# A change to a kernel

A Trainium2 kernel in Tile for eight cores. Each change is traced through the code before it is run; then its result is given, and at the end why.

## The reference

~~~python
import numpy as np
import jax
import jax.numpy as jnp
def _softmax(x, axis=-1):
    return jax.nn.softmax(x, axis=axis)
def _gelu(x):
    return jax.nn.gelu(x, approximate=True)
def _silu(x):
    return jax.nn.silu(x)
def _sigmoid(x):
    return jax.nn.sigmoid(x)
def _layernorm(x, axis=-1, eps=1e-05):
    m = jnp.mean(x, axis=axis, keepdims=True)
    v = jnp.var(x, axis=axis, keepdims=True)
    return (x - m) / jnp.sqrt(v + eps)
def _scatter_add(tgt, idx, src, axis=0):
    return tgt.at[idx].add(src)
def _segment_sum(src, seg, n):
    return jax.ops.segment_sum(src, seg, n)
kernel_name = 'mk_adj_preln_d1_adj_r2_5b83a6'
def setup_float32(seed: int=0):
    np.random.seed(seed)
    _w = jnp.asarray
    def _rec_inputs():
        import jax
        import jax.numpy as jnp
        _gk = jax.random.key(0)
        x = 0.0001732 + 1 * jax.random.normal(jax.random.fold_in(_gk, 1), (5120, 64), jnp.float32)
        _a = jax.random.bernoulli(jax.random.fold_in(_gk, 2), 0.000390625, (5120, 5120))
        _af = _a.astype(jnp.float32)
        _af = _af * jax.random.uniform(jax.random.fold_in(_gk, 3), (5120, 5120), jnp.float32, 0.05, 0.02)
        adj = _af
        return (x, adj)
    x, adj = _rec_inputs()
    def _L0_gnn_setup():
        import jax, jax.numpy as jnp
        import numpy as np
        N_USERS = 2048
        N_ITEMS = 3072
        EMB = 64
        LN_EPS = 1e-05
        key = jax.random.key(0)
        ks = jax.random.split(key, 10)
        N = N_USERS + N_ITEMS
        ego = jax.random.normal(ks[0], (N, EMB), jnp.float32)
        adj = (jax.random.uniform(ks[1], (N, N), jnp.float32) < 0.01).astype(jnp.float32) * 0.02
        xav = float(np.sqrt(6.0 / (EMB + EMB)))
        W_u = jax.random.uniform(ks[2], (EMB, EMB), jnp.float32, -xav, xav)
        W_i = jax.random.uniform(ks[3], (EMB, EMB), jnp.float32, -xav, xav)
        diag_u = jax.random.uniform(ks[4], (N_USERS,), jnp.float32, 0.99, 1.01)
        diag_i = jax.random.uniform(ks[5], (N_ITEMS,), jnp.float32, 0.99, 1.01)
        par_u = jax.random.uniform(ks[6], (2,), jnp.float32, 0.0, 0.99)
        par_i = jax.random.uniform(ks[7], (2,), jnp.float32, 0.0, 0.99)
        ln_gamma = jnp.ones((EMB,), jnp.float32)
        ln_beta = jnp.zeros((EMB,), jnp.float32)
        return {'ego_embeddings': ego, 'adj': adj, 'W_u': W_u, 'diag_u': diag_u, 'par_u': par_u, 'W_i': W_i, 'diag_i': diag_i, 'par_i': par_i, 'ln_gamma': ln_gamma, 'ln_beta': ln_beta}
    _L0_gnn_all = _L0_gnn_setup()
    _L0_gnn_in = {k: v for k, v in _L0_gnn_all.items() if k in ('W_u', 'diag_u', 'par_u', 'W_i', 'diag_i', 'par_i', 'ln_gamma', 'ln_beta')}
    del _L0_gnn_all
    return {'x': x, 'adj': adj, 'L0_gnn_W_u': _L0_gnn_in['W_u'], 'L0_gnn_diag_u': _L0_gnn_in['diag_u'], 'L0_gnn_par_u': _L0_gnn_in['par_u'], 'L0_gnn_W_i': _L0_gnn_in['W_i'], 'L0_gnn_diag_i': _L0_gnn_in['diag_i'], 'L0_gnn_par_i': _L0_gnn_in['par_i'], 'L0_gnn_ln_gamma': _L0_gnn_in['ln_gamma'], 'L0_gnn_ln_beta': _L0_gnn_in['ln_beta']}
def reference_float32(x, adj, L0_gnn_W_u, L0_gnn_diag_u, L0_gnn_par_u, L0_gnn_W_i, L0_gnn_diag_i, L0_gnn_par_i, L0_gnn_ln_gamma, L0_gnn_ln_beta):
    import jax
    import jax.numpy as jnp
    def _L0_gnn_ref(ego_embeddings, adj, W_u, diag_u, par_u, W_i, diag_i, par_i, ln_gamma, ln_beta):
        import jax, jax.numpy as jnp
        import numpy as np
        N_USERS = 2048
        N_ITEMS = 3072
        EMB = 64
        LN_EPS = 1e-05
        nu = diag_u.shape[0]
        res = ego_embeddings
        ego_u = ego_embeddings[:nu]
        ego_i = ego_embeddings[nu:]
        u = par_u[0] * par_u[1] * (diag_u[:, None] * ego_u @ W_u) + ego_u
        i = par_i[0] * par_i[1] * (diag_i[:, None] * ego_i @ W_i) + ego_i
        e = jnp.concatenate([u, i], axis=0)
        h = adj @ (adj.T @ e)
        mu = jnp.mean(h, axis=-1, keepdims=True)
        var = jnp.var(h, axis=-1, keepdims=True)
        out = (h - mu) * jax.lax.rsqrt(var + LN_EPS) * ln_gamma + ln_beta + res
        return out
    h = jnp.maximum(_layernorm(x, axis=-1), 0.0)
    x = x + _L0_gnn_ref(h, adj, L0_gnn_W_u, L0_gnn_diag_u, L0_gnn_par_u, L0_gnn_W_i, L0_gnn_diag_i, L0_gnn_par_i, L0_gnn_ln_gamma, L0_gnn_ln_beta)
    return x
_drawn_inputs = setup_float32
def setup_float32(seed=0):
    import zlib
    import numpy as np
    out = dict(_drawn_inputs(seed))
    spreads = {'L0_gnn_ln_gamma': (1.0, 0.2), 'L0_gnn_ln_beta': (0.0, 0.1)}
    factors = {'L0_gnn_diag_u': 8.0, 'L0_gnn_W_i': 4.257, 'L0_gnn_diag_i': 8.0}
    for name, (base, spread) in spreads.items():
        noise = np.random.default_rng([zlib.crc32(name.encode()), seed]).standard_normal(out[name].shape)
        drawn = base * np.exp(spread * noise) if base else spread * noise
        out[name] = jnp.asarray(drawn.astype(out[name].dtype))
    for name, factor in factors.items():
        out[name] = (out[name] * factor).astype(out[name].dtype)
    return out
def setup_inputs():
    return {k: jnp.asarray(v).astype(jnp.bfloat16) for k, v in setup_float32(0).items()}
def reference(**inputs):
    out = reference_float32(**{k: v.astype(jnp.float32) for k, v in inputs.items()})
    return jax.tree.map(lambda v: v.astype(jnp.bfloat16), out)
~~~

## The kernel

This version passes the check below.

~~~python
import concourse.bass as bass
import concourse.tile as tile
from concourse import mybir
from concourse.masks import make_identity
F32 = mybir.dt.float32
BF = mybir.dt.bfloat16
ALU = mybir.AluOpType
ACTF = mybir.ActivationFunctionType
EPS = 1e-5
GROUP = [list(range(8))]
GCOLS = [(0, 384), (384, 256)]
def input_shard_spec():
    every = ("core_a", "core_b", "hbm")
    return {"adj": (None, every), "x": (every, None)}
def kernel(tc, ins, outs):
    nc = tc.nc
    x, adj, out = ins["x"], ins["adj"], outs[0]
    pid = nc.partition_id()
    with tc.sbuf_pool(name="sb", bufs=1) as sp, tc.psum_pool(name="ps", bufs=1) as pp:
        X = sp.tile([128, 5, 64], BF, name="X")
        nc.sync.dma_start(out=X[:], in_=x[:, :].rearrange("(p m) f -> p m f", p=128))
        adjv = adj[:, :].rearrange("(d p m) c -> p d m c", d=8, p=128)
        A = [[None] * 8 for _ in GCOLS]
        for g, (c0, cw) in enumerate(GCOLS):
            for d in range(8):
                A[g][d] = sp.tile([128, 5, cw], BF, name=f"A{g}_{d}")
                nc.sync.dma_start(out=A[g][d][:], in_=adjv[:, d, :, c0:c0 + cw])
        Wr = sp.tile([128, 64], BF, name="Wr")
        Ws = sp.tile([128, 64], BF, name="Ws")
        par = sp.tile([128, 2], BF, name="par")
        aa = sp.tile([128, 1], F32, name="aa")
        DU = sp.tile([128, 8, 5], BF, name="DU")
        DI = sp.tile([128, 8, 5], BF, name="DI")
        gam = sp.tile([128, 64], BF, name="gam")
        bet = sp.tile([128, 64], BF, name="bet")
        warm = sp.tile([128, 1], F32, name="warm")
        nc.vector.memset(DU[:], 0.0)
        nc.vector.memset(DI[:], 0.0)
        nc.vector.memset(warm[:], 1.0)
        epsb = sp.tile([128, 1], F32, name="epsb")
        nc.vector.memset(epsb[:], EPS)
        nc.scalar.activation(warm[:], warm[:], ACTF.Sqrt)
        for i, s in enumerate("ui"):
            nc.scalar.dma_start(out=Wr[64 * i:64 * i + 64, :], in_=ins[f"L0_gnn_W_{s}"][:, :])
            nc.scalar.dma_start(out=par[64 * i:64 * i + 64, :], in_=ins[f"L0_gnn_par_{s}"][:].partition_broadcast(64))
        du, di = ins["L0_gnn_diag_u"], ins["L0_gnn_diag_i"]
        nc.scalar.dma_start(out=DU[:, 0:3, :], in_=du[0:1920].rearrange("(d p m) -> p d m", d=3, p=128))
        nc.scalar.dma_start(out=DU[0:25, 3, :], in_=du[1920:2045].rearrange("(p m) -> p m", m=5))
        nc.scalar.dma_start(out=DU[25:26, 3, 0:3], in_=du[2045:2048].unsqueeze(0))
        nc.scalar.dma_start(out=DI[25:26, 3, 3:5], in_=di[0:2].unsqueeze(0))
        nc.scalar.dma_start(out=DI[26:128, 3, :], in_=di[2:512].rearrange("(p m) -> p m", m=5))
        nc.scalar.dma_start(out=DI[:, 4:8, :], in_=di[512:3072].rearrange("(d p m) -> p d m", d=4, p=128))
        nc.scalar.dma_start(out=gam[:], in_=ins["L0_gnn_ln_gamma"][:].partition_broadcast(128))
        nc.scalar.dma_start(out=bet[:], in_=ins["L0_gnn_ln_beta"][:].partition_broadcast(128))
        idf = sp.tile([128, 128], F32, name="idf")
        ident = sp.tile([128, 128], BF, name="ident")
        make_identity(nc, idf[:])
        nc.gpsimd.tensor_copy(ident[:], idf[:])
        sel = sp.tile([128, 4, 4, 32], BF, name="sel")
        for b2 in range(2):
            for s in range(2):
                src = ident[:, 64 * b2:64 * b2 + 64].rearrange("p (j s) -> p s j", s=2)[:, s, :]
                nc.gpsimd.tensor_copy(sel[:, 2 * b2 + s, :, :], src.unsqueeze(1).broadcast_to([128, 4, 32]))
        def bank(tag, dt=F32, bufs=1):
            return pp.tile([128, 512 if dt == F32 else 1024], dt, name=tag, tag=tag, bufs=bufs)
        E = sp.tile([128, 8, 320], BF, name="E")
        sendA = sp.tile([128, 8, 192], BF, name="sendA")
        sendB = sp.tile([128, 8, 128], BF, name="sendB")
        RA = sp.tile([128, 8, 192], BF, name="RA")
        RB = sp.tile([128, 8, 128], BF, name="RB")
        FA = sp.tile([128, 8, 192], BF, name="FA")
        FB = sp.tile([128, 8, 128], BF, name="FB")
        with tc.collective(replica_groups=GROUP, shared_outs=[E[:], RA[:], RB[:], FA[:], FB[:]], sems=5) as cc:
            st = sp.tile([128, 5, 6], F32, name="st")
            mm, dd, vv, rs, nb, es = [sp.tile([128, 5], F32, name=f"s{i}") for i in range(6)]
            h0 = sp.tile([128, 5, 64], BF, name="h0")
            dh = sp.tile([128, 5, 2, 64], BF, name="dh")
            dhT = sp.tile([128, 5, 128], BF, name="dhT")
            e = sp.tile([128, 320], BF, name="e")
            V = nc.vector
            for m in range(5):
                V.bn_stats(st[:, m, :], X[:, m, :])
            V.tensor_tensor(dd[:], st[:, :, 1], st[:, :, 4], op=ALU.subtract)
            V.scalar_tensor_tensor(vv[:], st[:, :, 2], 64 * EPS, st[:, :, 5], op0=ALU.add, op1=ALU.add)
            V.scalar_tensor_tensor(dd[:], dd[:], 16.0, dd[:], op0=ALU.mult, op1=ALU.mult)
            V.tensor_tensor(vv[:], vv[:], dd[:], op=ALU.add)
            V.reciprocal(vv[:], vv[:])
            nc.scalar.activation(rs[:], vv[:], ACTF.Sqrt, scale=64.0)
            V.tensor_tensor(mm[:], st[:, :, 1], st[:, :, 4], op=ALU.add)
            V.scalar_tensor_tensor(nb[:], mm[:], -0.5, rs[:], op0=ALU.mult, op1=ALU.mult)
            for m in range(5):
                if m < 3:
                    nc.scalar.activation(h0[:, m, :], X[:, m, :], ACTF.Relu, bias=nb[:, m:m + 1], scale=rs[:, m:m + 1])
                else:
                    V.tensor_scalar(h0[:, m, :], X[:, m, :], rs[:, m:m + 1], nb[:, m:m + 1], op0=ALU.mult, op1=ALU.add)
            V.tensor_scalar(h0[:, 3:5, :], h0[:, 3:5, :], 0.0, None, op0=ALU.max)
            for i, (eng, DD) in enumerate([(nc.vector, DU), (nc.gpsimd, DI)]):
                eng.tensor_tensor(dh[:, :, i, :], h0[:], DD[:, bass.ds(pid, 1), :].rearrange("p a m -> p (a m)").unsqueeze(2)
                                  .broadcast_to([128, 5, 64]), op=ALU.mult)
            V.tensor_tensor(aa[:], par[:, 0:1], par[:, 1:2], op=ALU.mult)
            V.tensor_scalar(Ws[:], Wr[:], aa[:, 0:1], None, op0=ALU.mult)
            tp = bank("tr", BF, 2)
            for m in range(5):
                nc.tensor.transpose(tp[:, 128 * m:128 * m + 128], dh[:, m, :, :].rearrange("p a f -> p (a f)"), ident[:])
            V.tensor_copy(dhT[:].rearrange("p a f -> p (a f)"), tp[:, 0:640])
            ep = bank("H0")
            nc.tensor.matmul(ep[:, 0:320], lhsT=ident[:], rhs=h0[:].rearrange("p a f -> p (a f)"), start=True, stop=False,
                             skip_group_check=True)
            for m in range(5):
                nc.tensor.matmul(ep[:, 64 * m:64 * m + 64], lhsT=dhT[:, m, :], rhs=Ws[:], start=False, stop=True,
                                 skip_group_check=True)
            epv = ep[:, 0:320].rearrange("p (m f) -> p m f", m=5)
            V.tensor_reduce(out=es[:], in_=epv, axis=mybir.AxisListType.X, op=ALU.add)
            V.scalar_tensor_tensor(e[:].rearrange("p (m f) -> p m f", m=5), es[:].unsqueeze(2).broadcast_to([128, 5, 64]),
                                   -1.0 / 64, epv, op0=ALU.mult, op1=ALU.add)
            inc = cc.remote_dma_broadcast_einops(E[:], e[:], remote_sem=cc.sems[0], repeat="R p f -> S p R f")
            cc.wait_inc(cc.sems[0], inc, acquire=[E[:]])
            base = sp.tile([128, 5, 64], F32, name="base")
            nc.gpsimd.tensor_tensor(base[:], X[:], h0[:], op=ALU.add)
            nc.gpsimd.tensor_tensor(base[:], base[:], bet[:].unsqueeze(1).broadcast_to([128, 5, 64]), op=ALU.add)
            DT = [sp.tile([128, cw // 64, 32, 64], BF, name=f"DT{g}") for g, (c0, cw) in enumerate(GCOLS)]
            AN = [sp.tile([128, 8, cw // 128, 128], BF, name=f"AN{g}") for g, (c0, cw) in enumerate(GCOLS)]
            TS = sp.tile([128, 5, 64], BF, name="TS")
            TQ = sp.tile([128, 5, 4, 64], BF, name="TQ")
            H = None
            for g, (c0, cw) in enumerate(GCOLS):
                nblk = cw // 128
                blk0 = c0 // 128
                dper = 2 if nblk == 3 else 4
                TP = bank("TP")
                tp = None
                for d in range(8):
                    V.transpose(
                        DT[g][:].bitcast(F32)[:, :, 4 * d:4 * d + 4, :].rearrange("p b m i -> p m b i"),
                        A[g][d][:].bitcast(F32)[:, 1:5, :].rearrange("p m (b j) -> p m b j", j=32))
                    if d % dper == 0:
                        tp = bank("tr", BF, 2)
                    for k in range(nblk):
                        sl = ((d % dper) * nblk + k) * 128
                        nc.tensor.transpose(tp[:, sl:sl + 128], A[g][d][:, 0, 128 * k:128 * k + 128], ident[:])
                    if d % dper == dper - 1:
                        nc.scalar.copy(AN[g][:, d - dper + 1:d + 1, :, :].rearrange("p d k r -> p (d k r)"),
                                       tp[:, 0:dper * nblk * 128])
                for d in range(8):
                    for m in range(5):
                        for k in range(nblk):
                            nc.tensor.matmul(TP[:, 64 * k:64 * k + 64], lhsT=A[g][d][:, m, 128 * k:128 * k + 128],
                                             rhs=E[:, d, 64 * m:64 * m + 64], start=(d == 0 and m == 0 and k == 0),
                                             stop=(d == 7 and m == 4), skip_group_check=True)
                nc.scalar.copy(TS[:, blk0:blk0 + nblk, :].rearrange("p k f -> p (k f)"), TP[:, 0:64 * nblk])
                for k in range(nblk):
                    q4 = bank("tr", F32, 2)
                    for cb in range(4):
                        nc.tensor.matmul(q4[:, 64 * cb:64 * cb + 64], lhsT=sel[:, cb, :, :].rearrange("p q j -> p (q j)"),
                                         rhs=TS[:, blk0 + k, :], start=True, stop=True)
                    dst = TQ[:, blk0 + k, :, :].rearrange("p c f -> p (c f)")
                    if k % 2 == 0:
                        nc.scalar.copy(dst, q4[:, 0:256])
                    else:
                        V.tensor_copy(dst, q4[:, 0:256])
                if H is None:
                    H = [bank(f"H{q}") for q in range(4)]
                    HN = bank("HN")
                for d in range(8):
                    for k in range(nblk):
                        nc.tensor.matmul(HN[:, 64 * d:64 * d + 64], lhsT=AN[g][:, d, k, :], rhs=TS[:, blk0 + k, :],
                                         start=(g == 0 and d == 0 and k == 0), stop=(g == 1 and k == nblk - 1),
                                         skip_group_check=True)
                for w in range(2):
                    for k in range(nblk):
                        for b2 in range(2):
                            for s in range(2):
                                for h in range(2):
                                    for q in range(4):
                                        mv = DT[g][32 * q:32 * q + 32, 2 * k + b2, :, :].rearrange(
                                            "p (d w h) (i s) -> p w h s d i", d=8, w=2, s=2)[:, w, h, s]
                                        nc.tensor.matmul(
                                            H[q][64 * h:64 * h + 64, 256 * w:256 * w + 256],
                                            lhsT=TQ[32 * q:32 * q + 32, blk0 + k, 2 * b2 + s, :], rhs=mv,
                                            start=(g == 0 and w + k + b2 + s == 0),
                                            stop=(g == 1 and k == nblk - 1 and b2 + s == 2), skip_group_check=True)
            V.tensor_copy(sendA[:, :, 128:192], HN[:].rearrange("p (d f) -> p d f", d=8))
            FP = []
            for w, (snd, rcv) in enumerate([(sendA, RA), (sendB, RB)]):
                for q in range(4):
                    src = H[q][:, 256 * w:256 * w + 256].rearrange("p (d i) -> p d i", d=8)
                    dst = snd[:, :, 32 * q:32 * q + 32]
                    if q % 2 == 0:
                        V.tensor_copy(dst, src)
                    else:
                        nc.scalar.copy(dst, src)
                inc = cc.remote_dma_broadcast_einops(rcv[:], snd[:], remote_sem=cc.sems[1 + w], rearrange="R p S f -> S p R f")
                cc.wait_inc(cc.sems[1 + w], inc, acquire=[rcv[:]])
            for w, rcv in enumerate([RA, RB]):
                F = bank("tr", F32, 2)
                n = 3 - w
                for r in range(8):
                    if w == 0:
                        nc.tensor.matmul(F[:, 0:64], lhsT=ident[:], rhs=rcv[:, r, 128:192], start=(r == 0), stop=(r == 7),
                                         skip_group_check=True)
                    nc.tensor.matmul(F[:, 64 * n - 128:64 * n], lhsT=rcv[:, r, 0:128], rhs=ident[:], start=(r == 0 and w == 1),
                                     stop=(r == 7), skip_group_check=True)
                FP.append(F)
            for w, Fin in enumerate([FA, FB]):
                n = 3 - w
                F = FP[w][:, 0:64 * n].rearrange("p (m f) -> p m f", f=64)
                sq = sp.tile([128, n, 6], F32, name=f"sq{w}")
                v2 = sp.tile([128, n, 2], F32, name=f"v2{w}")
                r2 = sp.tile([128, n], F32, name=f"r2{w}")
                yn = sp.tile([128, n, 64], F32, name=f"yn{w}")
                Y = sp.tile([128, n * 64], BF, name=f"Y{w}")
                for m in range(n):
                    V.bn_stats(sq[:, m, :], F[:, m, :])
                for m in range(n):
                    V.bn_aggr(v2[:, m, :], sq[:, m, :])
                nc.scalar.activation(r2[:], v2[:, :, 1], ACTF.Sqrt, bias=epsb[:, 0:1])
                V.reciprocal(r2[:], r2[:])
                for m in range(n):
                    V.scalar_tensor_tensor(yn[:, m, :], F[:, m, :], r2[:, m:m + 1], gam[:], op0=ALU.mult, op1=ALU.mult)
                V.tensor_tensor(Y[:].rearrange("p (m f) -> p m f", f=64), yn[:], base[:, 3 * w:3 * w + n, :], op=ALU.add)
                inc = cc.remote_dma_broadcast_einops(Fin[:], Y[:], remote_sem=cc.sems[3 + w], repeat="R p f -> S p R f")
                cc.wait_inc(cc.sems[3 + w], inc, acquire=[Fin[:]])
        ov = out[:, :].rearrange("(r p m) f -> p r (m f)", r=8, p=128)
        nc.sync.dma_start(out=ov[:, :, 0:192], in_=FA[:])
        nc.scalar.dma_start(out=ov[:, :, 192:320], in_=FB[:])
~~~

## The check

Each version is built for the chip and then run in the instruction-level simulator with its race detector on. The run must end, and the outputs must be finite and agree with the reference within bounds. A version can fail by a data race, a semaphore race, a deadlock, NaN or inf, wrong values, a read of memory that it has not written, or a refusal by the build. The simulator fills memory that was never written with NaN and refuses most reads of bytes that still belong to an earlier tile. Tile gives a tile its slot at its first write; tiles of one tag take their slots in the order in which the code first writes them, while other ready work may be reordered; a deadlock over slots is found when the kernel is built.

## Change 1, to the kernel above

~~~diff
--- before.py
+++ after.py
@@ -6,61 +6,71 @@
 BF = mybir.dt.bfloat16
 ALU = mybir.AluOpType
 ACTF = mybir.ActivationFunctionType
+ET = mybir.EngineType
 EPS = 1e-5
 GROUP = [list(range(8))]
 GCOLS = [(0, 384), (384, 256)]
 def input_shard_spec():
-    every = ("core_a", "core_b", "hbm")
-    return {"adj": (None, every), "x": (every, None)}
+    return {"adj": (None, ("core_a", "core_b", "hbm"))}
 def kernel(tc, ins, outs):
     nc = tc.nc
+    V, S, P, T = nc.vector, nc.scalar, nc.gpsimd, nc.tensor
     x, adj, out = ins["x"], ins["adj"], outs[0]
-    pid = nc.partition_id()
-    with tc.sbuf_pool(name="sb", bufs=1) as sp, tc.psum_pool(name="ps", bufs=1) as pp:
+    def items(t):
+        return t[2048:5120, :].rearrange("(p r m) f -> p r m f", p=128, r=8)
+    def users(t):
+        return t[0:2048, :].rearrange("(p r m) f -> p r m f", p=128, r=8)
+    pid_s = nc.scalar.partition_id()
+    pid_v = nc.vector.partition_id()
+    with tc.sbuf_pool(name="sb", bufs=1) as sp, tc.psum_pool(name="ps", bufs=1) as pp, \
+            tc.manual_schedule(engines={ET.PE, ET.Activation, ET.DVE, ET.Pool, ET.SP}):
         X = sp.tile([128, 5, 64], BF, name="X")
-        nc.sync.dma_start(out=X[:], in_=x[:, :].rearrange("(p m) f -> p m f", p=128))
-        adjv = adj[:, :].rearrange("(d p m) c -> p d m c", d=8, p=128)
-        A = [[None] * 8 for _ in GCOLS]
-        for g, (c0, cw) in enumerate(GCOLS):
-            for d in range(8):
-                A[g][d] = sp.tile([128, 5, cw], BF, name=f"A{g}_{d}")
-                nc.sync.dma_start(out=A[g][d][:], in_=adjv[:, d, :, c0:c0 + cw])
-        Wr = sp.tile([128, 64], BF, name="Wr")
-        Ws = sp.tile([128, 64], BF, name="Ws")
-        par = sp.tile([128, 2], BF, name="par")
-        aa = sp.tile([128, 1], F32, name="aa")
-        DU = sp.tile([128, 8, 5], BF, name="DU")
-        DI = sp.tile([128, 8, 5], BF, name="DI")
+        AI = [[sp.tile([128, 6, cw], BF, name=f"AI{g}{u}") for u in range(4)] for g, (c0, cw) in enumerate(GCOLS)]
+        AU = [[sp.tile([128, 4, cw], BF, name=f"AU{g}{u}") for u in range(4)] for g, (c0, cw) in enumerate(GCOLS)]
+        def load_items(g, u):
+            c0, cw = GCOLS[g]
+            v = items(adj)[:, 2 * u:2 * u + 2, :, c0:c0 + cw].rearrange("p r m c -> p (r m) c")
+            nc.sync.dma_start(out=AI[g][u][:], in_=v)
+        def load_users(g, u):
+            c0, cw = GCOLS[g]
+            v = users(adj)[:, 2 * u:2 * u + 2, :, c0:c0 + cw].rearrange("p r m c -> p (r m) c")
+            nc.sync.dma_start(out=AU[g][u][:], in_=v)
+        load_users(0, 0)
+        load_users(0, 1)
+        S.dma_start(out=X[:, 0:3, :], in_=items(x).rearrange("p r m f -> p r (m f)")[:, bass.ds(pid_s, 1), :])
+        S.dma_start(out=X[:, 3:5, :], in_=users(x).rearrange("p r m f -> p r (m f)")[:, bass.ds(pid_s, 1), :])
+        W = sp.tile([64, 2, 64], BF, name="W")
+        Ws = sp.tile([64, 2, 64], BF, name="Ws")
+        par = sp.tile([64, 2, 2], BF, name="par")
+        aa = sp.tile([64, 2], F32, name="aa")
+        DI = sp.tile([128, 8, 3], BF, name="DI")
+        DU = sp.tile([128, 8, 2], BF, name="DU")
         gam = sp.tile([128, 64], BF, name="gam")
         bet = sp.tile([128, 64], BF, name="bet")
+        epsb = sp.tile([128, 1], F32, name="epsb")
         warm = sp.tile([128, 1], F32, name="warm")
-        nc.vector.memset(DU[:], 0.0)
-        nc.vector.memset(DI[:], 0.0)
-        nc.vector.memset(warm[:], 1.0)
-        epsb = sp.tile([128, 1], F32, name="epsb")
-        nc.vector.memset(epsb[:], EPS)
-        nc.scalar.activation(warm[:], warm[:], ACTF.Sqrt)
-        for i, s in enumerate("ui"):
-            nc.scalar.dma_start(out=Wr[64 * i:64 * i + 64, :], in_=ins[f"L0_gnn_W_{s}"][:, :])
-            nc.scalar.dma_start(out=par[64 * i:64 * i + 64, :], in_=ins[f"L0_gnn_par_{s}"][:].partition_broadcast(64))
-        du, di = ins["L0_gnn_diag_u"], ins["L0_gnn_diag_i"]
-        nc.scalar.dma_start(out=DU[:, 0:3, :], in_=du[0:1920].rearrange("(d p m) -> p d m", d=3, p=128))
-        nc.scalar.dma_start(out=DU[0:25, 3, :], in_=du[1920:2045].rearrange("(p m) -> p m", m=5))
-        nc.scalar.dma_start(out=DU[25:26, 3, 0:3], in_=du[2045:2048].unsqueeze(0))
-        nc.scalar.dma_start(out=DI[25:26, 3, 3:5], in_=di[0:2].unsqueeze(0))
-        nc.scalar.dma_start(out=DI[26:128, 3, :], in_=di[2:512].rearrange("(p m) -> p m", m=5))
-        nc.scalar.dma_start(out=DI[:, 4:8, :], in_=di[512:3072].rearrange("(d p m) -> p d m", d=4, p=128))
-        nc.scalar.dma_start(out=gam[:], in_=ins["L0_gnn_ln_gamma"][:].partition_broadcast(128))
-        nc.scalar.dma_start(out=bet[:], in_=ins["L0_gnn_ln_beta"][:].partition_broadcast(128))
-        idf = sp.tile([128, 128], F32, name="idf")
+        nc.sync.dma_start(out=W[:, 0, :], in_=ins["L0_gnn_W_i"][:, :])
+        nc.sync.dma_start(out=W[:, 1, :], in_=ins["L0_gnn_W_u"][:, :])
+        load_items(0, 0)
+        load_items(0, 1)
+        load_users(0, 2)
+        V.memset(epsb[:], EPS)
+        V.memset(warm[:], 1.0)
+        S.activation(warm[:], warm[:], ACTF.Sqrt)
         ident = sp.tile([128, 128], BF, name="ident")
-        make_identity(nc, idf[:])
-        nc.gpsimd.tensor_copy(ident[:], idf[:])
+        make_identity(nc, ident[:])
+        P.dma_start(out=par[:, 0, :], in_=ins["L0_gnn_par_i"][:].partition_broadcast(64))
+        P.dma_start(out=par[:, 1, :], in_=ins["L0_gnn_par_u"][:].partition_broadcast(64))
+        P.dma_start(out=DI[:], in_=ins["L0_gnn_diag_i"][:].rearrange("(p r m) -> p r m", p=128, r=8))
+        P.dma_start(out=DU[:], in_=ins["L0_gnn_diag_u"][:].rearrange("(p r m) -> p r m", p=128, r=8))
+        P.tensor_tensor(aa[:], par[:, :, 0], par[:, :, 1], op=ALU.mult)
+        P.tensor_tensor(Ws[:], W[:], aa[:].unsqueeze(2).broadcast_to([64, 2, 64]), op=ALU.mult)
         sel = sp.tile([128, 4, 4, 32], BF, name="sel")
-        for b2 in range(2):
-            for s in range(2):
-                src = ident[:, 64 * b2:64 * b2 + 64].rearrange("p (j s) -> p s j", s=2)[:, s, :]
-                nc.gpsimd.tensor_copy(sel[:, 2 * b2 + s, :, :], src.unsqueeze(1).broadcast_to([128, 4, 32]))
+        cen = sp.tile([128, 128], BF, name="cen")
+        V.tensor_copy(cen[:], ident[:])
+        for a in range(2):
+            blk = cen[64 * a:64 * a + 64, 64 * a:64 * a + 64]
+            V.tensor_scalar(blk, blk, -1.0 / 64, None, op0=ALU.add)
         def bank(tag, dt=F32, bufs=1):
             return pp.tile([128, 512 if dt == F32 else 1024], dt, name=tag, tag=tag, bufs=bufs)
         E = sp.tile([128, 8, 320], BF, name="E")
@@ -70,117 +80,163 @@
         RB = sp.tile([128, 8, 128], BF, name="RB")
         FA = sp.tile([128, 8, 192], BF, name="FA")
         FB = sp.tile([128, 8, 128], BF, name="FB")
+        DT = [sp.tile([128, cw // 64, 32, 64], BF, name=f"DT{g}") for g, (c0, cw) in enumerate(GCOLS)]
+        AN = [sp.tile([128, 4, 2, cw // 128, 128], BF, name=f"AN{g}") for g, (c0, cw) in enumerate(GCOLS)]
+        TS = sp.tile([128, 5, 64], BF, name="TS")
+        TQ = sp.tile([128, 5, 4, 64], BF, name="TQ")
+        def tr_items(g, u):
+            V.transpose(DT[g][:].bitcast(F32)[:, :, 4 * u:4 * u + 4, :].rearrange("p b (r h) i -> p r h b i", h=2),
+                        AI[g][u][:].bitcast(F32).rearrange("p (r m) (b j) -> p r m b j", r=2, j=32)[:, :, 1:3])
+        def tr_users(g, u):
+            V.transpose(DT[g][:].bitcast(F32)[:, :, 16 + 4 * u:20 + 4 * u, :].rearrange("p b n i -> p n b i"),
+                        AU[g][u][:].bitcast(F32).rearrange("p n (b j) -> p n b j", j=32))
+        def pe_tr(g, u):
+            nblk = GCOLS[g][1] // 128
+            tp = bank("tr", BF, 2)
+            for r in range(2):
+                for k in range(nblk):
+                    sl = (r * nblk + k) * 128
+                    T.transpose(tp[:, sl:sl + 128], AI[g][u][:, 3 * r, 128 * k:128 * k + 128], ident[:])
+            S.copy(AN[g][:, u, :, :, :].rearrange("p r k c -> p (r k c)"), tp[:, 0:256 * nblk])
+        TP = None
+        first = [True, True]
+        def s1(g, u, kind, last=False):
+            nblk = GCOLS[g][1] // 128
+            for r in range(2):
+                for mi in range(3 if kind == "i" else 2):
+                    m = mi if kind == "i" else 3 + mi
+                    src = AI[g][u][:, 3 * r + mi, :] if kind == "i" else AU[g][u][:, 2 * r + mi, :]
+                    for k in range(nblk):
+                        T.matmul(TP[:, 192 * g + 64 * k:192 * g + 64 * k + 64], lhsT=src[:, 128 * k:128 * k + 128],
+                                 rhs=E[:, 2 * u + r, 64 * m:64 * m + 64], start=first[g], stop=last, skip_group_check=True)
+                        first[g] = False
+        def replicate_t(g):
+            c0, cw = GCOLS[g]
+            nblk, blk0 = cw // 128, c0 // 128
+            S.copy(TS[:, blk0:blk0 + nblk, :].rearrange("p k f -> p (k f)"), TP[:, 192 * g:192 * g + 64 * nblk])
+            for k in range(nblk):
+                q4 = bank("tr", F32, 2)
+                for cb in range(4):
+                    T.matmul(q4[:, 64 * cb:64 * cb + 64], lhsT=sel[:, cb, :, :].rearrange("p q j -> p (q j)"),
+                             rhs=TS[:, blk0 + k, :], start=True, stop=True)
+                dst = TQ[:, blk0 + k, :, :].rearrange("p c f -> p (c f)")
+                if k % 2 == 0:
+                    S.copy(dst, q4[:, 0:256])
+                else:
+                    V.tensor_copy(dst, q4[:, 0:256])
+        H, HN = None, None
+        def s2_pe(g):
+            c0, cw = GCOLS[g]
+            nblk, blk0 = cw // 128, c0 // 128
+            for d in range(8):
+                for k in range(nblk):
+                    T.matmul(HN[:, 64 * d:64 * d + 64], lhsT=AN[g][:, d // 2, d % 2, k, :], rhs=TS[:, blk0 + k, :],
+                             start=(g == 0 and d == 0 and k == 0), stop=(g == 1 and k == nblk - 1), skip_group_check=True)
+        def s2(g):
+            c0, cw = GCOLS[g]
+            nblk, blk0 = cw // 128, c0 // 128
+            for w in range(2):
+                for k in range(nblk):
+                    for b2 in range(2):
+                        for s in range(2):
+                            for h in range(2):
+                                for q in range(4):
+                                    blk = DT[g][32 * q:32 * q + 32, 2 * k + b2, 16 * w:16 * w + 16, :]
+                                    mv = blk.rearrange("p (r h) (i s) -> p h s r i", h=2, s=2)[:, h, s]
+                                    T.matmul(H[q][64 * h:64 * h + 64, 256 * w:256 * w + 256],
+                                             lhsT=TQ[32 * q:32 * q + 32, blk0 + k, 2 * b2 + s, :], rhs=mv,
+                                             start=(g == 0 and w + k + b2 + s == 0),
+                                             stop=(g == 1 and k == nblk - 1 and b2 + s == 2), skip_group_check=True)
         with tc.collective(replica_groups=GROUP, shared_outs=[E[:], RA[:], RB[:], FA[:], FB[:]], sems=5) as cc:
             st = sp.tile([128, 5, 6], F32, name="st")
-            mm, dd, vv, rs, nb, es = [sp.tile([128, 5], F32, name=f"s{i}") for i in range(6)]
-            h0 = sp.tile([128, 5, 64], BF, name="h0")
-            dh = sp.tile([128, 5, 2, 64], BF, name="dh")
-            dhT = sp.tile([128, 5, 128], BF, name="dhT")
+            mm, dd, vv, rs = [sp.tile([128, 5], F32, name=f"s{i}") for i in range(4)]
+            xr = sp.tile([128, 5, 64], BF, name="xr")
+            dh = sp.tile([128, 5, 64], BF, name="dh")
+            dhT = sp.tile([64, 5, 128], BF, name="dhT")
             e = sp.tile([128, 320], BF, name="e")
-            V = nc.vector
             for m in range(5):
                 V.bn_stats(st[:, m, :], X[:, m, :])
+            V.tensor_tensor(mm[:], st[:, :, 1], st[:, :, 4], op=ALU.add)
+            V.tensor_scalar(mm[:], mm[:], 0.5, None, op0=ALU.mult)
+            for m in range(5):
+                V.tensor_scalar(xr[:, m, :], X[:, m, :], mm[:, m:m + 1], 0.0, op0=ALU.subtract, op1=ALU.max)
+            for Dx, lo, hi in [(DI, 0, 3), (DU, 3, 5)]:
+                V.tensor_tensor(dh[:, lo:hi, :], xr[:, lo:hi, :], Dx[:, bass.ds(pid_v, 1), :].rearrange("p a m -> p (a m)")
+                                .unsqueeze(2).broadcast_to([128, hi - lo, 64]), op=ALU.mult)
             V.tensor_tensor(dd[:], st[:, :, 1], st[:, :, 4], op=ALU.subtract)
             V.scalar_tensor_tensor(vv[:], st[:, :, 2], 64 * EPS, st[:, :, 5], op0=ALU.add, op1=ALU.add)
             V.scalar_tensor_tensor(dd[:], dd[:], 16.0, dd[:], op0=ALU.mult, op1=ALU.mult)
             V.tensor_tensor(vv[:], vv[:], dd[:], op=ALU.add)
             V.reciprocal(vv[:], vv[:])
-            nc.scalar.activation(rs[:], vv[:], ACTF.Sqrt, scale=64.0)
-            V.tensor_tensor(mm[:], st[:, :, 1], st[:, :, 4], op=ALU.add)
-            V.scalar_tensor_tensor(nb[:], mm[:], -0.5, rs[:], op0=ALU.mult, op1=ALU.mult)
-            for m in range(5):
-                if m < 3:
-                    nc.scalar.activation(h0[:, m, :], X[:, m, :], ACTF.Relu, bias=nb[:, m:m + 1], scale=rs[:, m:m + 1])
-                else:
-                    V.tensor_scalar(h0[:, m, :], X[:, m, :], rs[:, m:m + 1], nb[:, m:m + 1], op0=ALU.mult, op1=ALU.add)
-            V.tensor_scalar(h0[:, 3:5, :], h0[:, 3:5, :], 0.0, None, op0=ALU.max)
-            for i, (eng, DD) in enumerate([(nc.vector, DU), (nc.gpsimd, DI)]):
-                eng.tensor_tensor(dh[:, :, i, :], h0[:], DD[:, bass.ds(pid, 1), :].rearrange("p a m -> p (a m)").unsqueeze(2)
-                                  .broadcast_to([128, 5, 64]), op=ALU.mult)
-            V.tensor_tensor(aa[:], par[:, 0:1], par[:, 1:2], op=ALU.mult)
-            V.tensor_scalar(Ws[:], Wr[:], aa[:, 0:1], None, op0=ALU.mult)
+            S.activation(rs[:], vv[:], ACTF.Sqrt, scale=64.0)
             tp = bank("tr", BF, 2)
             for m in range(5):
-                nc.tensor.transpose(tp[:, 128 * m:128 * m + 128], dh[:, m, :, :].rearrange("p a f -> p (a f)"), ident[:])
-            V.tensor_copy(dhT[:].rearrange("p a f -> p (a f)"), tp[:, 0:640])
+                T.transpose(tp[0:64, 128 * m:128 * m + 128], dh[:, m, :], ident[:])
+            V.tensor_copy(dhT[:].rearrange("p a f -> p (a f)"), tp[0:64, 0:640])
             ep = bank("H0")
-            nc.tensor.matmul(ep[:, 0:320], lhsT=ident[:], rhs=h0[:].rearrange("p a f -> p (a f)"), start=True, stop=False,
-                             skip_group_check=True)
-            for m in range(5):
-                nc.tensor.matmul(ep[:, 64 * m:64 * m + 64], lhsT=dhT[:, m, :], rhs=Ws[:], start=False, stop=True,
-                                 skip_group_check=True)
-            epv = ep[:, 0:320].rearrange("p (m f) -> p m f", m=5)
-            V.tensor_reduce(out=es[:], in_=epv, axis=mybir.AxisListType.X, op=ALU.add)
-            V.scalar_tensor_tensor(e[:].rearrange("p (m f) -> p m f", m=5), es[:].unsqueeze(2).broadcast_to([128, 5, 64]),
-                                   -1.0 / 64, epv, op0=ALU.mult, op1=ALU.add)
+            T.matmul(ep[:, 0:320], lhsT=ident[:], rhs=xr[:].rearrange("p a f -> p (a f)"), start=True, stop=False,
+                     skip_group_check=True)
+            for m in range(5):
+                T.matmul(ep[:, 64 * m:64 * m + 64], lhsT=dhT[:, m, :], rhs=Ws[:, 0 if m < 3 else 1, :], start=False, stop=True,
+                         skip_group_check=True)
+            V.tensor_tensor(e[:].rearrange("p (m f) -> p m f", m=5), ep[:, 0:320].rearrange("p (m f) -> p m f", m=5),
+                            rs[:].unsqueeze(2).broadcast_to([128, 5, 64]), op=ALU.mult)
             inc = cc.remote_dma_broadcast_einops(E[:], e[:], remote_sem=cc.sems[0], repeat="R p f -> S p R f")
             cc.wait_inc(cc.sems[0], inc, acquire=[E[:]])
+            V.tensor_copy(AI[0][2][0:1, 0, 0:1], e[0:1, 0:1])
+            load_items(0, 2)
+            load_users(0, 3)
+            load_items(0, 3)
+            for u in range(4):
+                load_items(1, u)
+                load_users(1, u)
+            nc.sync.dma_start(out=gam[:], in_=ins["L0_gnn_ln_gamma"][:].partition_broadcast(128))
+            nc.sync.dma_start(out=bet[:], in_=ins["L0_gnn_ln_beta"][:].partition_broadcast(128))
+            for b2 in range(2):
+                for s in range(2):
+                    src = ident[:, 64 * b2:64 * b2 + 64].rearrange("p (j s) -> p s j", s=2)[:, s, :]
+                    P.tensor_copy(sel[:, 2 * b2 + s, :, :], src.unsqueeze(1).broadcast_to([128, 4, 32]))
             base = sp.tile([128, 5, 64], F32, name="base")
-            nc.gpsimd.tensor_tensor(base[:], X[:], h0[:], op=ALU.add)
-            nc.gpsimd.tensor_tensor(base[:], base[:], bet[:].unsqueeze(1).broadcast_to([128, 5, 64]), op=ALU.add)
-            DT = [sp.tile([128, cw // 64, 32, 64], BF, name=f"DT{g}") for g, (c0, cw) in enumerate(GCOLS)]
-            AN = [sp.tile([128, 8, cw // 128, 128], BF, name=f"AN{g}") for g, (c0, cw) in enumerate(GCOLS)]
-            TS = sp.tile([128, 5, 64], BF, name="TS")
-            TQ = sp.tile([128, 5, 4, 64], BF, name="TQ")
-            H = None
-            for g, (c0, cw) in enumerate(GCOLS):
-                nblk = cw // 128
-                blk0 = c0 // 128
-                dper = 2 if nblk == 3 else 4
-                TP = bank("TP")
-                tp = None
-                for d in range(8):
-                    V.transpose(
-                        DT[g][:].bitcast(F32)[:, :, 4 * d:4 * d + 4, :].rearrange("p b m i -> p m b i"),
-                        A[g][d][:].bitcast(F32)[:, 1:5, :].rearrange("p m (b j) -> p m b j", j=32))
-                    if d % dper == 0:
-                        tp = bank("tr", BF, 2)
-                    for k in range(nblk):
-                        sl = ((d % dper) * nblk + k) * 128
-                        nc.tensor.transpose(tp[:, sl:sl + 128], A[g][d][:, 0, 128 * k:128 * k + 128], ident[:])
-                    if d % dper == dper - 1:
-                        nc.scalar.copy(AN[g][:, d - dper + 1:d + 1, :, :].rearrange("p d k r -> p (d k r)"),
-                                       tp[:, 0:dper * nblk * 128])
-                for d in range(8):
-                    for m in range(5):
-                        for k in range(nblk):
-                            nc.tensor.matmul(TP[:, 64 * k:64 * k + 64], lhsT=A[g][d][:, m, 128 * k:128 * k + 128],
-                                             rhs=E[:, d, 64 * m:64 * m + 64], start=(d == 0 and m == 0 and k == 0),
-                                             stop=(d == 7 and m == 4), skip_group_check=True)
-                nc.scalar.copy(TS[:, blk0:blk0 + nblk, :].rearrange("p k f -> p (k f)"), TP[:, 0:64 * nblk])
-                for k in range(nblk):
-                    q4 = bank("tr", F32, 2)
-                    for cb in range(4):
-                        nc.tensor.matmul(q4[:, 64 * cb:64 * cb + 64], lhsT=sel[:, cb, :, :].rearrange("p q j -> p (q j)"),
-                                         rhs=TS[:, blk0 + k, :], start=True, stop=True)
-                    dst = TQ[:, blk0 + k, :, :].rearrange("p c f -> p (c f)")
-                    if k % 2 == 0:
-                        nc.scalar.copy(dst, q4[:, 0:256])
-                    else:
-                        V.tensor_copy(dst, q4[:, 0:256])
-                if H is None:
-                    H = [bank(f"H{q}") for q in range(4)]
-                    HN = bank("HN")
-                for d in range(8):
-                    for k in range(nblk):
-                        nc.tensor.matmul(HN[:, 64 * d:64 * d + 64], lhsT=AN[g][:, d, k, :], rhs=TS[:, blk0 + k, :],
-                                         start=(g == 0 and d == 0 and k == 0), stop=(g == 1 and k == nblk - 1),
-                                         skip_group_check=True)
-                for w in range(2):
-                    for k in range(nblk):
-                        for b2 in range(2):
-                            for s in range(2):
-                                for h in range(2):
-                                    for q in range(4):
-                                        mv = DT[g][32 * q:32 * q + 32, 2 * k + b2, :, :].rearrange(
-                                            "p (d w h) (i s) -> p w h s d i", d=8, w=2, s=2)[:, w, h, s]
-                                        nc.tensor.matmul(
-                                            H[q][64 * h:64 * h + 64, 256 * w:256 * w + 256],
-                                            lhsT=TQ[32 * q:32 * q + 32, blk0 + k, 2 * b2 + s, :], rhs=mv,
-                                            start=(g == 0 and w + k + b2 + s == 0),
-                                            stop=(g == 1 and k == nblk - 1 and b2 + s == 2), skip_group_check=True)
+            P.tensor_tensor(base[:], xr[:], rs[:].unsqueeze(2).broadcast_to([128, 5, 64]), op=ALU.mult)
+            P.tensor_tensor(base[:], base[:], X[:], op=ALU.add)
+            P.tensor_tensor(base[:], base[:], bet[:].unsqueeze(1).broadcast_to([128, 5, 64]), op=ALU.add)
+            TP = bank("TP")
+            for u in range(2):
+                tr_users(0, u)
+            for u in range(2):
+                pe_tr(0, u)
+                tr_items(0, u)
+            tr_users(0, 2)
+            for u in range(2):
+                s1(0, u, "u")
+            for u in range(2):
+                s1(0, u, "i")
+            s1(0, 2, "u")
+            pe_tr(0, 2)
+            tr_items(0, 2)
+            s1(0, 2, "i")
+            tr_users(0, 3)
+            pe_tr(0, 3)
+            s1(0, 3, "u")
+            s1(0, 3, "i", last=True)
+            tr_items(0, 3)
+            replicate_t(0)
+            H = [bank(f"H{q}") for q in range(4)]
+            HN = bank("HN")
+            s2_pe(0)
+            s2(0)
+            for u in range(4):
+                tr_items(1, u)
+                pe_tr(1, u)
+                s1(1, u, "i")
+                if u < 3:
+                    tr_users(1, u)
+                s1(1, u, "u", last=(u == 3))
+            replicate_t(1)
+            tr_users(1, 3)
+            s2_pe(1)
             V.tensor_copy(sendA[:, :, 128:192], HN[:].rearrange("p (d f) -> p d f", d=8))
-            FP = []
+            s2(1)
             for w, (snd, rcv) in enumerate([(sendA, RA), (sendB, RB)]):
                 for q in range(4):
                     src = H[q][:, 256 * w:256 * w + 256].rearrange("p (d i) -> p d i", d=8)
@@ -188,38 +244,38 @@
                     if q % 2 == 0:
                         V.tensor_copy(dst, src)
                     else:
-                        nc.scalar.copy(dst, src)
+                        S.copy(dst, src)
                 inc = cc.remote_dma_broadcast_einops(rcv[:], snd[:], remote_sem=cc.sems[1 + w], rearrange="R p S f -> S p R f")
                 cc.wait_inc(cc.sems[1 + w], inc, acquire=[rcv[:]])
-            for w, rcv in enumerate([RA, RB]):
+            for w, (rcv, Fin) in enumerate([(RA, FA), (RB, FB)]):
+                n = 3 - w
                 F = bank("tr", F32, 2)
-                n = 3 - w
                 for r in range(8):
                     if w == 0:
-                        nc.tensor.matmul(F[:, 0:64], lhsT=ident[:], rhs=rcv[:, r, 128:192], start=(r == 0), stop=(r == 7),
-                                         skip_group_check=True)
-                    nc.tensor.matmul(F[:, 64 * n - 128:64 * n], lhsT=rcv[:, r, 0:128], rhs=ident[:], start=(r == 0 and w == 1),
-                                     stop=(r == 7), skip_group_check=True)
-                FP.append(F)
-            for w, Fin in enumerate([FA, FB]):
-                n = 3 - w
-                F = FP[w][:, 0:64 * n].rearrange("p (m f) -> p m f", f=64)
+                        T.matmul(F[:, 0:64], lhsT=ident[:], rhs=rcv[:, r, 128:192], start=(r == 0), stop=(r == 7),
+                                 skip_group_check=True)
+                    T.matmul(F[:, 64 * n - 128:64 * n], lhsT=rcv[:, r, 0:128], rhs=cen[:], start=(r == 0 and w == 1),
+                             stop=(r == 7), skip_group_check=True)
+                F = F[:, 0:64 * n].rearrange("p (m f) -> p m f", f=64)
                 sq = sp.tile([128, n, 6], F32, name=f"sq{w}")
                 v2 = sp.tile([128, n, 2], F32, name=f"v2{w}")
                 r2 = sp.tile([128, n], F32, name=f"r2{w}")
                 yn = sp.tile([128, n, 64], F32, name=f"yn{w}")
-                Y = sp.tile([128, n * 64], BF, name=f"Y{w}")
+                Y = sp.tile([128, n, 64], BF, name=f"Y{w}")
                 for m in range(n):
                     V.bn_stats(sq[:, m, :], F[:, m, :])
                 for m in range(n):
                     V.bn_aggr(v2[:, m, :], sq[:, m, :])
-                nc.scalar.activation(r2[:], v2[:, :, 1], ACTF.Sqrt, bias=epsb[:, 0:1])
+                S.activation(r2[:], v2[:, :, 1], ACTF.Sqrt, bias=epsb[:, 0:1])
+                if w == 0:
+                    V.scalar_tensor_tensor(yn[:, 0, :], F[:, 0, :], v2[:, 0, 0:1], gam[:], op0=ALU.subtract, op1=ALU.mult)
+                V.tensor_tensor(yn[:, n - 2:n, :], F[:, n - 2:n, :], gam[:].unsqueeze(1).broadcast_to([128, 2, 64]), op=ALU.mult)
                 V.reciprocal(r2[:], r2[:])
                 for m in range(n):
-                    V.scalar_tensor_tensor(yn[:, m, :], F[:, m, :], r2[:, m:m + 1], gam[:], op0=ALU.mult, op1=ALU.mult)
-                V.tensor_tensor(Y[:].rearrange("p (m f) -> p m f", f=64), yn[:], base[:, 3 * w:3 * w + n, :], op=ALU.add)
-                inc = cc.remote_dma_broadcast_einops(Fin[:], Y[:], remote_sem=cc.sems[3 + w], repeat="R p f -> S p R f")
+                    V.scalar_tensor_tensor(Y[:, m, :], yn[:, m, :], r2[:, m:m + 1], base[:, 3 * w + m, :],
+                                           op0=ALU.mult, op1=ALU.add)
+                inc = cc.remote_dma_broadcast_einops(Fin[:], Y[:].rearrange("p m f -> p (m f)"), remote_sem=cc.sems[3 + w],
+                                                     repeat="R p f -> S p R f")
                 cc.wait_inc(cc.sems[3 + w], inc, acquire=[Fin[:]])
-        ov = out[:, :].rearrange("(r p m) f -> p r (m f)", r=8, p=128)
-        nc.sync.dma_start(out=ov[:, :, 0:192], in_=FA[:])
-        nc.scalar.dma_start(out=ov[:, :, 192:320], in_=FB[:])
+        nc.sync.dma_start(out=items(out), in_=FA[:].rearrange("p r (m f) -> p r m f", f=64))
+        nc.scalar.dma_start(out=users(out), in_=FB[:].rearrange("p r (m f) -> p r m f", f=64))
~~~

### Trace

1. The hunks, in the diff's order.
 - Head: `x` leaves the shard spec; two engine-specific partition ids; `tc.manual_schedule` over five engines.
 - Loads: `AI`/`AU` replace `A`; rows are split as `(p r m)` separately for items and users.
 - Constants: `W`, `Ws`, `par`, `aa`, `DI`, `DU` reshaped; `cen` added; `ident` built directly in BF.
 - Helpers `tr_items`, `tr_users`, `pe_tr`, `s1`, `replicate_t`, `s2_pe`, `s2`, on tags `tr`, `TP`, `H0..3`, `HN`.
 - Front: `xr` replaces `h0`; `e` is no longer centred.
 - A dummy copy into `AI[0][2]`, then late loads; `sel` and `base` move later.
 - Main order rewritten; `F` per `w`; centring by `cen`; new output views.

2. Shards and rows. `x` has no spec entry, like the diagonals, so it is taken as whole: 5120 rows. Items are 2048:5120 = 128·8·3 rows, users 2048 = 128·8·2. Core r owns items 2048+24p+3r+m and users 16p+2r+m. `DI` indexes 24p+3r+m and `DU` 16p+2r+m, so the diagonals agree. `adj` keeps 640 columns per core. Row order may be any permutation as long as E, the sends and the output use the same one.

3. X load. The destination `X[:, 0:3, :]` is [128,3,64], while the source is [128,1,192]. Does this differ in size? Both hold 192 contiguous elements per partition. Whether the builder insists on identical shapes is not shown; the Trainium skill does not say. This remains a small doubt. `X[:, 3:5, :]` is 128 elements on both sides.

4. E against the adjacency. `load_items` for u=1 takes r=2,3; row 3r'+mi of `AI` is core 2u+r', m=mi. `s1` uses `E[:, 2*u + r, 64*m:...]`, so u=3, r=1, mi=2 gives core 7, m=2. Users use m=3+mi and `AU` row 2r+mi: the last is core 7, m=4. All 40 pairs per group are met once: the calls for g=0 are u and i for 0..3, and for g=1 the same.

5. TP flags. `TP` is one bank: g=0 uses columns 0:192, g=1 uses 192:320. Does the g=1 start wipe g=0? The Trainium skill's PSUM page says `first_mm` clears the bits of the whole bank, not data. The g=0 sums are finished and copied to `TS` before g=1 begins on TensorE, since the q4 matmuls wait for `TS`. Columns k=1,2 find clear bits and overwrite at their first trip. No partial sum is lost.

6. PE transposes. For g=0, `sl` runs (r·3+k)·128 up to 640, ending at 768 of 1024 BF columns; `AN[g][:, u]` as (r k c) has the same 768 order. For g=1 it is 512. `s2_pe` reads `d // 2, d % 2`, i.e. u,r.

7. DVE transposes. `tr_items` writes slots 4u+2r+h from m=1+h; `tr_users` writes 16+4u+2r+m. Thus w=0 holds slot 2·core+h for items m=1,2 and w=1 slot 16+2·core+h for m=3,4. `s2` slices 16w:16w+16 and splits `(r h)` with h=2: r is eight cores. The moving shape is [32,8,32], N=256, matching the 256-column output. Is the item operand too deep? It has free dims r,h,b,j, four, or two after merging h, b and j; the SBUF skill page names a 4-D layout for operands. The output merges r and h. This fits, though the transpose instruction's own limit is not stated. `tr_users(1,3)` comes late, but before `s2(1)`; all sixteen calls exist.

8. H and HN. H starts once per q and h at w=k=b2=s=0; w=1 columns then find clear bits. HN starts once. `ep` shares tag `H0`, but its last reader, the `e` multiply, precedes the H writes. Banks: tr 2, TP 1, H 4, HN 1 = 8. Row tiles q write separate banks.

9. Front arithmetic. With rs positive, relu(LN)=rs·max(x−mean,0), so h0 = rs·xr. `ep` = xr + (xr·diag)@(a·W), K=64 with `dhT` [64,5,128] and `Ws[:, 0]` for items; multiplying by rs gives e. Is the missing centring wrong? Averaging over f commutes with the adjacency products, and the output stage subtracts it: m=0 by `v2[:, 0, 0:1]`, the others by `cen`. `cen` has diagonal 63/64 and −1/64 within each 64-block, both exact in BF, and zero across blocks. Extra BF rounding of the uncentred mean is possible but of the order of 2^-9 of the values.

10. Dummy gate. `V.tensor_copy(AI[0][2][0:1, 0, 0:1], e[0:1, 0:1])` is followed by `load_items(0, 2)`, which rewrites all of the tile, so the byte never reaches a matmul once Tile orders that write-after-write. Can SP stall for ever? The load waits for V, V for `ep`, `ep` for X (scalar queue), W (on SP, issued earlier) and `par` (Pool). Nothing needed for e sits behind the gate.

11. Order with in-order engines. Each producer precedes its consumer in the printed order: `sel` and `base` on Pool follow the E wait, `bet` is issued on SP without any wait on Pool, and `replicate_t` follows `sel`. A sequential program order leaves no cycle of data waits. In tag `tr`, each tile is drained by a copy or, for F, by `Y`, printed before the tile two uses later. Dropping `FP` only shortens lifetimes.

12. Collectives. Five semaphores, each used for one exchange. FA is sent and waited for before F for w=1; RB was already acquired, and every core runs the same order. No wait can be met by another exchange.

13. Output stage. For w=0, `yn[:, 0]` = (F−mean)·gam and `yn[:, 1:3]` = F·gam; then `Y` = yn·r2+base[3w+m], with base = rs·xr + X + bet. Each yn slice is written before its read. For n=2, `n-2:n` covers both. F's start for w=0 is on the ident matmul, so columns 64:192 overwrite at r=0. One PSUM input per vector instruction. FA [128,8,3,64] matches `items(out)`, and users likewise; every row is covered.

14. Weighing. No step followed to a failure. The riskiest new access is the dummy write into `AI[0][2]` before its load; it closes because `load_items(0, 2)` covers the whole tile and is issued after it. The open doubts are builder ones: the X shapes and the item transpose's depth. The forecast is that it passes.

Verdict before the run: it passes the check (chance of passing: 77 in 100).

### Result

The version passed the check.

## Why change 1 passed

A near version gave wrong values:

~~~text
AssertionError: relative error 2.787165e-01 > 2e-2
assert 0.2787165142094201 < 0.02
~~~

From that version to this one (the hunks that bear on the fault; 7 others are left out):

~~~diff
--- before.py
+++ after.py
@@ -26,12 +26,10 @@
             tc.manual_schedule(engines={ET.PE, ET.Activation, ET.DVE, ET.Pool, ET.SP}):
         X = sp.tile([128, 5, 64], BF, name="X")
-        AI = [[sp.tile([128, 3, 2, cw], BF, name=f"AI{g}{u}") for u in range(4)] for g, (c0, cw) in enumerate(GCOLS)]
+        AI = [[sp.tile([128, 6, cw], BF, name=f"AI{g}{u}") for u in range(4)] for g, (c0, cw) in enumerate(GCOLS)]
         AU = [[sp.tile([128, 4, cw], BF, name=f"AU{g}{u}") for u in range(4)] for g, (c0, cw) in enumerate(GCOLS)]
         def load_items(g, u):
             c0, cw = GCOLS[g]
-            for m in range(3):
-                pass
             v = items(adj)[:, 2 * u:2 * u + 2, :, c0:c0 + cw].rearrange("p r m c -> p (r m) c")
-            nc.sync.dma_start(out=AI[g][u][:].rearrange("p m r c -> p (m r) c"), in_=v)
+            nc.sync.dma_start(out=AI[g][u][:], in_=v)
         def load_users(g, u):
             c0, cw = GCOLS[g]
@@ -82,6 +86,6 @@
         TQ = sp.tile([128, 5, 4, 64], BF, name="TQ")
         def tr_items(g, u):
-            V.transpose(DT[g][:].bitcast(F32)[:, :, 4 * u:4 * u + 4, :].rearrange("p b n i -> p n b i"),
-                        AI[g][u][:].rearrange("p m r c -> p (m r) c").bitcast(F32)[:, 2:6, :].rearrange("p n (b j) -> p n b j", j=32))
+            V.transpose(DT[g][:].bitcast(F32)[:, :, 4 * u:4 * u + 4, :].rearrange("p b (r h) i -> p r h b i", h=2),
+                        AI[g][u][:].bitcast(F32).rearrange("p (r m) (b j) -> p r m b j", r=2, j=32)[:, :, 1:3])
         def tr_users(g, u):
             V.transpose(DT[g][:].bitcast(F32)[:, :, 16 + 4 * u:20 + 4 * u, :].rearrange("p b n i -> p n b i"),
@@ -93,5 +97,5 @@
                 for k in range(nblk):
                     sl = (r * nblk + k) * 128
-                    T.transpose(tp[:, sl:sl + 128], AI[g][u][:, 0, r, 128 * k:128 * k + 128], ident[:])
+                    T.transpose(tp[:, sl:sl + 128], AI[g][u][:, 3 * r, 128 * k:128 * k + 128], ident[:])
             S.copy(AN[g][:, u, :, :, :].rearrange("p r k c -> p (r k c)"), tp[:, 0:256 * nblk])
         TP = None
@@ -102,5 +106,5 @@
                 for mi in range(3 if kind == "i" else 2):
                     m = mi if kind == "i" else 3 + mi
-                    src = AI[g][u][:, mi, r, :] if kind == "i" else AU[g][u][:, 2 * r + mi, :]
+                    src = AI[g][u][:, 3 * r + mi, :] if kind == "i" else AU[g][u][:, 2 * r + mi, :]
                     for k in range(nblk):
                         T.matmul(TP[:, 192 * g + 64 * k:192 * g + 64 * k + 64], lhsT=src[:, 128 * k:128 * k + 128],
@@ -139,8 +143,5 @@
                                 for q in range(4):
                                     blk = DT[g][32 * q:32 * q + 32, 2 * k + b2, 16 * w:16 * w + 16, :]
-                                    if w == 0:
-                                        mv = blk.rearrange("p (u h r) (i s) -> p h s u r i", u=4, h=2, s=2)[:, h, s]
-                                    else:
-                                        mv = blk.rearrange("p (r h) (i s) -> p h s r i", h=2, s=2)[:, h, s]
+                                    mv = blk.rearrange("p (r h) (i s) -> p h s r i", h=2, s=2)[:, h, s]
                                     T.matmul(H[q][64 * h:64 * h + 64, 256 * w:256 * w + 256],
                                              lhsT=TQ[32 * q:32 * q + 32, blk0 + k, 2 * b2 + s, :], rhs=mv,
~~~

The place most easily broken is the row order inside an item tile. `load_items` fills six rows in the source order `"p r m c -> p (r m) c"`. In the passing version `AI` is [128, 6, cw], so row 3r+m holds core 2u+r, block m. `s1` reads `3 * r + mi`, `pe_tr` reads `3 * r`, and `tr_items` splits `(r m)` with r=2, so every reader agrees with the load.

The near version sent the same source order into `AI[g][u][:].rearrange("p m r c -> p (m r) c")`. Slot 2m+r then received source row 2m+r, meaning r = index//3 and m = index%3. Only slots 0 and 5 match their label. Slot 1, read as m=0, r=1, holds r=0, m=1; slots 2, 3 and 4 are wrong too. Its `s1` paired four of six rows with the wrong block of `E`, and its transposes fed wrong rows to the second product. Its `s2` split `(u h r)` matched the label, not the contents.

All bytes were written and finite, so the run ended only in `relative error 2.787165e-01 > 2e-2`. The message names no tile, but the printed views show the mismatch by arithmetic. The rule, that reshaping reorders no data in a copy, comes from the code.

On a chip. No chip run of this version is shown, and a pass in the simulator leaves that open.

The trace in hindsight. The forecast was right. Step 4 decided it: "row 3r'+mi of `AI` is core 2u+r', m=mi", with steps 6 and 7 for the other readers.

False: step 11, "for F, by `Y`": `Y` reads `yn`; the last readers of `F` are the instructions writing `yn`. No `tr` tile follows the two `F` tiles. Step 11 also says "without any wait on Pool": the gated SP loads before `bet` wait for `e`, hence for `Ws`, made on Pool; no cycle follows, since `Ws` precedes `base` there. Step 12, "waited for before F for w=1": `cc.wait_inc` executes nothing here, and that `F` never reads `FA`. Step 11's "follow the E wait" holds likewise only of the printed order: `sel` and `base` touch no `E`, so that declaration does not hold them.

The pass settles the doubts of step 3 (the X shapes) and step 7 (transpose depth), and step 2's guess that `x` arrives whole.

To carry over. When a load merges two row axes into one, check that the destination view and every reader decode the index in the source's order, by trying the middle indices, since the first and last agree under either order.
